# Sandwich kernel (attention plus gated FFN): scheduling of row-tiled side matmul blocks over three rotating PSUM banks

A Trainium2 kernel in raw Bass, reviewed for correctness before it was run.

## The reference

~~~python
import numpy as np
import jax
import jax.numpy as jnp
def _softmax(x, axis=-1):
    return jax.nn.softmax(x, axis=axis)
def _gelu(x):
    return jax.nn.gelu(x, approximate=True)
def _silu(x):
    return jax.nn.silu(x)
def _sigmoid(x):
    return jax.nn.sigmoid(x)
def _layernorm(x, axis=-1, eps=1e-05):
    m = jnp.mean(x, axis=axis, keepdims=True)
    v = jnp.var(x, axis=axis, keepdims=True)
    return (x - m) / jnp.sqrt(v + eps)
def _scatter_add(tgt, idx, src, axis=0):
    return tgt.at[idx].add(src)
def _segment_sum(src, seg, n):
    return jax.ops.segment_sum(src, seg, n)
kernel_name = 'mk_sandwich_d1_jaxref_r4_83e46d'
def setup_inputs(seed: int=0):
    np.random.seed(seed)
    _w = jnp.asarray
    def _L0_attn_setup():
        import jax, jax.numpy as jnp
        import numpy as np
        D_MODEL = 256
        NUM_HEADS = 16
        HEAD_DIM = D_MODEL // NUM_HEADS
        key = jax.random.key(seed)
        ks = jax.random.split(key, 5)
        B, S = (1, 1024)
        scale = 0.02
        return {'x': jax.random.normal(ks[0], (B, S, D_MODEL), dtype=jnp.float32), 'w_q': jax.random.normal(ks[1], (D_MODEL, D_MODEL), dtype=jnp.float32) * scale, 'w_k': jax.random.normal(ks[2], (D_MODEL, D_MODEL), dtype=jnp.float32) * scale, 'w_v': jax.random.normal(ks[3], (D_MODEL, D_MODEL), dtype=jnp.float32) * scale, 'w_o': jax.random.normal(ks[4], (D_MODEL, D_MODEL), dtype=jnp.float32) * scale}
    _L0_attn_in = _L0_attn_setup()
    def _L0_ffn_setup():
        import jax, jax.numpy as jnp
        import numpy as np
        DIM = 256
        def _reference_tuple_inner(x, W_r, W_k, W_v, mu_r, mu_k):
            B, T, C = x.shape
            x_prev = jnp.concatenate([jnp.zeros((B, 1, C), x.dtype), x[:, :-1, :]], axis=1)
            xr = mu_r * x + (1.0 - mu_r) * x_prev
            xk = mu_k * x + (1.0 - mu_k) * x_prev
            r = jax.nn.sigmoid(jnp.einsum('btc,dc->btd', xr, W_r))
            k = jnp.einsum('btc,dc->btd', xk, W_k)
            k_act = jnp.square(jax.nn.relu(k))
            out = r * jnp.einsum('btc,dc->btd', k_act, W_v)
            new_state = x[:, -1, :]
            return (out, new_state)
        key = jax.random.key(seed)
        ks = jax.random.split(key, 6)
        B, T, C = (8, 512, DIM)
        x = jax.random.normal(ks[0], (B, T, C), dtype=jnp.float32)
        s = 1.0 / np.sqrt(C)
        W_r = jax.random.uniform(ks[1], (C, C), jnp.float32, -s, s)
        W_k = jax.random.uniform(ks[2], (C, C), jnp.float32, -s, s)
        W_v = jax.random.uniform(ks[3], (C, C), jnp.float32, -s, s)
        mu_r = jax.random.uniform(ks[4], (C,), jnp.float32)
        mu_k = jax.random.uniform(ks[5], (C,), jnp.float32)
        return {'x': x, 'W_r': W_r, 'W_k': W_k, 'W_v': W_v, 'mu_r': mu_r, 'mu_k': mu_k}
    _L0_ffn_in = _L0_ffn_setup()
    _d = {'L0_attn_x': _L0_attn_in['x'], 'L0_attn_w_q': _L0_attn_in['w_q'], 'L0_attn_w_k': _L0_attn_in['w_k'], 'L0_attn_w_v': _L0_attn_in['w_v'], 'L0_attn_w_o': _L0_attn_in['w_o'], 'L0_ffn_W_r': _L0_ffn_in['W_r'], 'L0_ffn_W_k': _L0_ffn_in['W_k'], 'L0_ffn_W_v': _L0_ffn_in['W_v'], 'L0_ffn_mu_r': _L0_ffn_in['mu_r'], 'L0_ffn_mu_k': _L0_ffn_in['mu_k']}
    _x0 = _d['L0_attn_x']
    _d['L0_attn_x'] = jax.random.normal(jax.random.fold_in(jax.random.key(seed), 1), (8, 1024, 256), dtype=_x0.dtype)
    del _x0
    return _d
def reference(L0_attn_x, L0_attn_w_q, L0_attn_w_k, L0_attn_w_v, L0_attn_w_o, L0_ffn_W_r, L0_ffn_W_k, L0_ffn_W_v, L0_ffn_mu_r, L0_ffn_mu_k):
    def _L0_attn_ref(x, w_q, w_k, w_v, w_o):
        import jax, jax.numpy as jnp
        import numpy as np
        D_MODEL = 256
        NUM_HEADS = 16
        HEAD_DIM = D_MODEL // NUM_HEADS
        B, S, _ = x.shape
        q = x @ w_q.T
        k = x @ w_k.T
        v = x @ w_v.T
        q = q.reshape(B, S, NUM_HEADS, HEAD_DIM)
        k = k.reshape(B, S, NUM_HEADS, HEAD_DIM)
        v = v.reshape(B, S, NUM_HEADS, HEAD_DIM)
        scale = HEAD_DIM ** (-0.5)
        scores = jnp.einsum('bqhd,bkhd->bhqk', q, k) * scale
        weights = jax.nn.softmax(scores, axis=-1)
        out = jnp.einsum('bhqk,bkhd->bqhd', weights, v)
        concat = out.reshape(B, S, D_MODEL)
        return concat @ w_o.T
    def _L0_ffn_ref(x, W_r, W_k, W_v, mu_r, mu_k):
        import jax, jax.numpy as jnp
        import numpy as np
        DIM = 256
        def _reference_tuple_inner(x, W_r, W_k, W_v, mu_r, mu_k):
            B, T, C = x.shape
            x_prev = jnp.concatenate([jnp.zeros((B, 1, C), x.dtype), x[:, :-1, :]], axis=1)
            xr = mu_r * x + (1.0 - mu_r) * x_prev
            xk = mu_k * x + (1.0 - mu_k) * x_prev
            r = jax.nn.sigmoid(jnp.einsum('btc,dc->btd', xr, W_r))
            k = jnp.einsum('btc,dc->btd', xk, W_k)
            k_act = jnp.square(jax.nn.relu(k))
            out = r * jnp.einsum('btc,dc->btd', k_act, W_v)
            new_state = x[:, -1, :]
            return (out, new_state)
        return _reference_tuple_inner(x, W_r, W_k, W_v, mu_r, mu_k)[0]
    x = L0_attn_x
    x = x + _layernorm(_L0_attn_ref(_layernorm(x, axis=-1), L0_attn_w_q, L0_attn_w_k, L0_attn_w_v, L0_attn_w_o), axis=-1)
    x = x + _layernorm(_L0_ffn_ref(_layernorm(x, axis=-1), L0_ffn_W_r, L0_ffn_W_k, L0_ffn_W_v, L0_ffn_mu_r, L0_ffn_mu_k), axis=-1)
    return x
_drawn_inputs = setup_inputs
def setup_inputs(seed=0):
    import zlib
    import numpy as np
    out = dict(_drawn_inputs(seed))
    spreads = {}
    factors = {}
    for name, (base, spread) in spreads.items():
        noise = np.random.default_rng([zlib.crc32(name.encode()), seed]).standard_normal(out[name].shape)
        drawn = base * np.exp(spread * noise) if base else spread * noise
        out[name] = jnp.asarray(drawn.astype(out[name].dtype))
    for name, factor in factors.items():
        out[name] = (out[name] * factor).astype(out[name].dtype)
    return out
~~~

## The kernel before

This version failed with a data race:

~~~text
PsumBankConflict: PSUM bank conflict (core 0): PE WRITE(M0) and the earlier PE WRITE(M0) both use PSUM bank 5, partitions 0-31, and nothing orders them: the earlier instruction is PE instruction #1270 and engine PE is only synchronized with PE instructions through #1261. PSUM collision: two Tensor Engine matmuls from different row tiles (stationary operands at SBUF partitions 64 and 0, tiling mode 64x128) write the same PSUM bank quadrant (partitions 0-127 and 0-127) without ordering. The PE array runs different row tiles of one tiling mode concurrently; on trn2 this is NRT error 1004 (PSUM_COLLISION) at 4 or more fp32 columns per matmul and silently wrong sums at 1-2 columns. Order the two with a semaphore wait, or put them on different banks. (neuron-cc's scheduler fences such pairs, in a pass concourse does not run; Tile serializes the accesses to each PSUM bank.)
Prior Instruction I-11813 :  PE Matmult out=[dt.float32@M0_set+256:[[512, 128], [1, 256]]] in=[dt.float32r@WH_set+231168:[[3584, 64], [1, 256]], dt.float32r@cT1_set+66432:[[1024, 64], [1, 128]]] start_tensor_calc=False stop_tensor_calc=True tile_size=(64, 128) tile_position=(64, 0)  update:S[s_pe]++1
Current Instruction I-11824 :  PE Matmult out=[dt.float32@M0_set:[[512, 128], [1, 512]]] in=[dt.float32r@xnT0_set:[[2048, 64], [1, 512]], dt.float32r@WH_set:[[3584, 64], [1, 128]]] start_tensor_calc=True stop_tensor_calc=False tile_size=(64, 128) tile_position=(0, 0) 
~~~

~~~python
from contextlib import ExitStack
import collections
import itertools
import concourse.bass as bass
import numpy as np
from concourse import mybir
F32 = mybir.dt.float32
F32R = mybir.dt.float32r
BF16 = mybir.dt.bfloat16
I32 = mybir.dt.int32
ALU = mybir.AluOpType
ACT = mybir.ActivationFunctionType
AX = mybir.AxisListType
B, S, D, H = 8, 1024, 256, 16
EPS = 1e-5
SCALE = 0.25
RANGE = 40.0
TERMS = ((0, 0), (0, 1), (1, 0))
REST = "rest"
Q_RUNS = ((0, 0, 1), (1, 0, 2))
K_RUNS = ((0, 0, 2), (2, 0, 1))
ROWS, SHIFT = 50, 48
W_NAMES = ("wq", "wk", "wv", "wo", "wkf", "wvf", "wr")
class Engine:
    def __init__(self, sem):
        self.sem, self.n, self.queue = sem, 0, []
    def op(self, fn, *waits):
        self.n += 1
        self.queue.append((fn, waits, self.sem, 1))
        return (self.sem, self.n)
    def last(self):
        return (self.sem, self.n)
    def quiet(self, fn, *waits):
        self.queue.append((fn, waits, None, 0))
    def dma(self, fn, counter, *waits):
        counter[1] += 16
        self.queue.append((fn, waits, counter[0], 16))
        return (counter[0], counter[1])
def sandwich_kernel(nc, x, wpack, consts, out):
    with ExitStack() as ctx:
        def sb(name, shape, dt=F32):
            return ctx.enter_context(nc.sbuf_tensor(name, shape, dt))
        def sem(name):
            return ctx.enter_context(nc.semaphore(name))
        WH = sb("WH", [128, 7, 2, 256], F32R)
        WL = sb("WL", [128, 7, 2, 256], F32R)
        ident = sb("ident", [128, 128])
        mask = sb("mask", [128, 128])
        mu = sb("mu", [128, 4])
        ones = sb("ones", [128, 1])
        half = sb("half", [128, 8])
        xA = sb("xA", [128, 8, 256])
        xB = [sb(f"xB{i}", [128, 4, 256]) for i in range(2)]
        xnT = [sb(f"xnT{i}", [128, 2, 1024], F32R) for i in range(2)]
        A = sb("A", [128, 1024])
        Bf = [sb(f"B{i}", [128, 1024], F32R) for i in range(2)]
        C = [sb(f"C{i}", [128, 1024], F32R) for i in range(2)]
        Z = sb("Z", [128, 2, 516])
        CC = sb("CC", [128, 2, 16, 32])
        T = [sb(f"T{i}", [128, 512]) for i in range(2)]
        cT = [sb(f"cT{i}", [128, 1024], F32R) for i in range(2)]
        parts = [[sb(f"p{i}{j}", [128, 512])[:, :] for j in range(2)] for i in range(2)]
        parts.append([CC[:, :, :, :].rearrange("p m y r -> p (m y r)")[:, j * 512:j * 512 + 512] for j in range(2)])
        parts.append([Z[:, :, :].rearrange("p a b -> p (a b)")[:, j * 512:j * 512 + 512] for j in range(2)])
        scratch = [sb(f"scratch{i}", [128, 512]) for i in range(3)]
        QS = [sb(f"QS{i}", [128, 2, 1024], F32R) for i in range(4)]
        KS = [sb(f"KS{i}", [128, 2, 1024], F32R) for i in range(4)]
        PT = [sb(f"PT{i}", [128, 4, 512]) for i in range(2)]
        V = [sb(f"V{i}", [128, 8, 16, 17]) for i in range(2)]
        st = sb("st", [128, 8, 6])
        mv = sb("mv", [128, 8, 2])
        ve = sb("ve", [128, 8])
        rs1 = sb("rs1", [128, 8])
        sth = sb("sth", [128, 4, 6])
        mvh = sb("mvh", [128, 4, 2])
        veh = sb("veh", [128, 4])
        rsh = sb("rsh", [128, 4])
        rec = sb("rec", [128, 16])
        gsm = sb("gsm", [128, 8])
        carry = sb("carry", [128, 2])
        flag = sb("flag", [1, 1], I32)
        mx = sb("mx", [128, 32])
        PS = [ctx.enter_context(nc.psum_tensor(f"S{i}", [128, 2, 512], F32)) for i in range(2)]
        PO = ctx.enter_context(nc.psum_tensor("O", [128, 512], F32))
        PM = [ctx.enter_context(nc.psum_tensor(f"M{i}", [128, 512], F32)) for i in range(3)]
        pe, act, dve, pool = (Engine(sem(f"s_{n}")) for n in ("pe", "act", "dve", "pool"))
        sp = Engine(None)
        s_const = [sem("s_const"), 0]
        s_w = [[sem(f"s_w{i}"), 0] for i in range(4)]
        s_xa = [[sem(f"s_xa{i}"), 0] for i in range(2)]
        s_xb = [[sem(f"s_xb{i}"), 0] for i in range(2)]
        s_out = [[sem(f"s_out{i}"), 0] for i in range(2)]
        s_qk = [[sem(f"s_qk{i}"), 0] for i in range(4)]
        s_first = [[sem(f"s_first{i}"), 0] for i in range(2)]
        s_scr = [[sem(f"s_scr{i}"), 0] for i in range(4)]
        scr = nc.dram_tensor("scr", [2, 16, 2, 16, 1024], F32, kind="Internal").ap()
        scr_half = [nc.dram_tensor(f"scr{n}", [2, 8, 2, 16, 512], F32, kind="Internal").ap() for n in range(2)]
        stored, scr_read = {}, {}
        g_pe, g_dve, g_sp = sem("g_pe"), sem("g_dve"), sem("g_sp")
        state = {"xA_read": None, "qk_read": None, "ln1": {}}
        x_here = {}
        def load_xa(b):
            for g in range(2):
                x_here[b, g] = sp.dma(lambda e, g=g: e.dma_start(
                    xA[:, 4 * g:4 * g + 4, :], x[b, g * 512:g * 512 + 512, :].rearrange("(t p) c -> p t c", p=128)),
                    s_xa[g], state["xA_read"])
        load_xa(0)
        sp.dma(lambda e: e.dma_start(ident[:, :], consts[:, 0:128]), s_const)
        sp.dma(lambda e: e.dma_start(mask[:, :], consts[:, 128:256]), s_const)
        c_here = sp.dma(lambda e: e.dma_start(mu[:, :], wpack[:, 3584:3588]), s_const)
        stage = {}
        xb_flat = [xB[i][:, :, :].rearrange("p t c -> p (t c)") for i in range(2)]
        for dst, names in ((A, ("wq", "wk")), (xb_flat[0], ("wv", "wo")), (xb_flat[1], ("wkf", "wvf")),
                           (T[0], ("wr",))):
            n = W_NAMES.index(names[0])
            tok = sp.dma(lambda e, dst=dst, n=n, k=len(names): e.dma_start(
                dst[:, 0:512 * k], wpack[:, 512 * n:512 * (n + k)]), s_w[n // 2])
            for k, name in enumerate(names):
                stage[name] = (dst[:, 512 * k:512 * k + 512], tok)
        pool.op(lambda e: e.memset(ones[:, :], 1.0))
        half_set = pool.op(lambda e: e.memset(half[:, :], -0.5))
        rows_set = {}
        def shift_rows(i):
            for a in range(2):
                rows = slice(64 * a + 32, 64 * a + 64)
                t = pool.op(lambda e, rows=rows: e.memset(KS[i][rows, :, :].bitcast(F32), 1.0), pool.last())
                rows_set[i] = pool.op(lambda e, rows=rows: e.memset(QS[i][rows, :, :].bitcast(F32), 0.0), t)
        for i in range(2):
            v_ones = dve.op(lambda e, i=i: e.memset(V[i][:, :, :, 16:17], 1.0))
        po_set = dve.op(lambda e: e.memset(PO[:, :], 1.0))
        bank_free = [[], [], []]
        waiting, halfway = collections.deque(), collections.deque()
        tile = [[], []]
        now = [None, None]
        spent, due = [0.0, 0.0], [0.0]
        made = [0]
        resting = []
        class Block:
            def __init__(self, half, ready, done):
                self.half, self.ready, self.done = half, ready, done
                self.behind = 0.0
        def until_rest(work):
            for said in work or ():
                if said == REST:
                    resting.append(work)
                    return
        def put(a):
            cost, fn, waits = tile[a].pop(0)
            spent[a] += cost
            if tile[a]:
                pe.quiet(fn, *waits)
            else:
                now[a].token = pe.op(fn, *waits)
            if a == 0:
                for block in halfway:
                    block.behind += cost
            if not tile[a]:
                block, now[a] = now[a], None
                if a == 0:
                    halfway.append(block)
                else:
                    until_rest(block.done(block.bank, PM[block.bank], block.token))
        def begin(a, wait):
            if a == 0:
                if not waiting or len(halfway) > 1 or (halfway and now[1] is not None):
                    return False
                ready = waiting[0].ready()
                if ready is None:
                    return False
                block = waiting.popleft()
                block.bank = made[0] % 3
                made[0] += 1
                tile[0] = [(cost, fn, ()) for cost, fn in block.half(PM[block.bank], 0)]
                tile[0][0] = (*tile[0][0][:2], (*ready, *bank_free[block.bank]))
            else:
                if not halfway or not (halfway[0].behind > .3 or wait):
                    return False
                block = halfway.popleft()
                tile[1] = [(cost, fn, ()) for cost, fn in block.half(PM[block.bank], 1)]
                tile[1][0] = (*tile[1][0][:2], (block.token,))
            now[a] = block
            return True
        def pump(quota):
            due[0] += quota
            for a in range(2):
                spent[a] = max(spent[a], due[0] - 2 * quota)
            while True:
                stuck = 0
                for a in sorted(range(2), key=lambda a: spent[a]):
                    if not tile[a] and not begin(a, not tile[0]):
                        stuck += 1
                    elif spent[a] + tile[a][0][0] / 2 > due[0]:
                        stuck += 1
                    else:
                        put(a)
                        break
                if stuck == 2:
                    return
        def run_all():
            while waiting or halfway or tile[0] or tile[1] or resting:
                pump(10.0)
                again, resting[:] = resting[:], []
                for work in again:
                    until_rest(work)
        def rows_of(a):
            return slice(64 * a, 64 * a + 64)
        def feature_half(name, mt, moving):
            n = W_NAMES.index(name)
            def half(m, a):
                rows, out = rows_of(a), []
                for k, (c, (i, j)) in enumerate(itertools.product(range(2), TERMS)):
                    w = (WH, WL)[i][rows, n, c, mt * 128:mt * 128 + 128]
                    out.append((.216, lambda e, k=k, w=w, v=moving(j, c, rows): e.matmul(
                        m[:, :], w, v, start=(a == 0 and k == 0), stop=(a == 1 and k == 5))))
                return out
            return half
        def token_half(name, still):
            n = W_NAMES.index(name)
            def half(m, a):
                rows, out = rows_of(a), []
                for k, (t, c, (i, j)) in enumerate(itertools.product(range(2), range(2), TERMS)):
                    w = (WH, WL)[j][rows, n, c, :]
                    out.append((.117, lambda e, k=k, t=t, w=w, v=still(i, c, t, rows): e.matmul(
                        m[:, t * 256:t * 256 + 256], v, w, start=(a == 0 and k == 0),
                        stop=(a == 1 and k % 6 == 5), skip_group_check=True)))
                return out
            return half
        def turn_half(src):
            def half(m, a):
                rows = rows_of(a)
                return [(.109, lambda e, t=t: e.transpose(m[:, t * 128 + 64 * a:t * 128 + 64 * a + 64],
                                                          src(t, rows), ident[rows, rows])) for t in range(4)]
            return half
        scratch_free = [[], [], []]
        lent = [0]
        def borrow():
            k = lent[0] % 3
            lent[0] += 1
            return k, scratch[k], scratch_free[k]
        copier = ["act"]
        def side():
            return dve if copier[0] == "act" else pool
        def copy(dst, src, *waits):
            if copier[0] == "act":
                return act.op(lambda e: e.activation(dst, src, ACT.Copy), *waits)
            return dve.op(lambda e: e.tensor_copy(dst, src), *waits)
        v_ready = {}
        v_read = {}
        qk_ready, first_ready = {}, {}
        quad_done = {}
        part_read = [[], [], [], []]
        xnt_ready = {}
        ln1_r = {}
        def ln1_stats(b, g):
            ts = range(4 * g, 4 * g + 4)
            toks = [dve.op(lambda e, t=t: e.bn_stats(st[:, t, :], xA[:, t, :]), x_here[b, g]) for t in ts]
            for t, k in zip(ts, toks):
                d = dve.op(lambda e, t=t: e.bn_aggr(mv[:, t, :], st[:, t, :]), k)
            cols = slice(4 * g, 4 * g + 4)
            p = pool.op(lambda e, cols=cols: e.tensor_scalar(ve[:, cols], mv[:, cols, 1], EPS, None, ALU.add),
                        d, rows_set.get(3))
            ln1_r[g] = pool.op(lambda e, cols=cols: e.tensor_tensor(rs1[:, cols], ve[:, cols], half[:, cols],
                                                                    ALU.pow), p, half_set)
        def ln1_norm(b, g):
            for t in range(4 * g, 4 * g + 4):
                d = dve.op(lambda e, t=t: e.tensor_scalar(xA[:, t, :], xA[:, t, :], mv[:, t, 0:1],
                                                          rs1[:, t:t + 1], ALU.subtract, ALU.mult), ln1_r[g])
            state["ln1"][b, g] = d
        def p_turn(b, c, g):
            def ready():
                return (state["ln1"][b, g], c_here) if (b, g) in state["ln1"] else None
            def done(k, m, p):
                cols = slice(g * 512, g * 512 + 512)
                d = copy(xnT[0][:, c, cols], m[:, :], p, state["qk_read"])
                d = dve.op(lambda e: e.tensor_tensor(xnT[1][:, c, cols], m[:, :], xnT[0][:, c, cols].bitcast(F32),
                                                     ALU.subtract), d)
                bank_free[k] = [d]
                xnt_ready[b, c, g] = d
                state["xA_read"] = p
            return Block(turn_half(lambda t, rows: xA[rows, 4 * g + t, c * 128:c * 128 + 128]), ready, done)
        def xnt_of(b, g, *more):
            def ready():
                found = [xnt_ready.get((b, c, g)) for c in range(2)]
                return None if None in found else (*found, *(split_of[name] for name in more))
            return ready
        def p_qk(b, i, mt, n):
            cols = slice(n * 512, n * 512 + 512)
            def done(k, m, p):
                state["qk_read"] = p
                u = i if (b, mt, n) != (0, 0, 1) else 2 + i
                hi, lo = parts[u]
                h = copy(hi.bitcast(F32R), m[:, :], p, *part_read[u])
                d = dve.op(lambda e: e.tensor_tensor(lo.bitcast(F32R), m[:, :], hi, ALU.subtract), h)
                bank_free[k] = [d]
                for j in range(2):
                    dst = scr_half[n][i, :, j, :, :] if (b, mt) == (0, 0) else scr[i, 8 * mt:8 * mt + 8, j, :, cols]
                    tok = sp.dma(lambda e, j=j, dst=dst: e.dma_start(dst, parts[u][j]), s_scr[u],
                                 (h, d)[j], *scr_read.get(mt, []))
                part_read[u] = [tok]
                stored.setdefault((b, mt), {})[u] = tok
            return Block(feature_half(("wq", "wk")[i], mt, lambda j, c, rows: xnT[j][rows, c, cols]),
                         xnt_of(b, n, "wk"), done)
        def p_v(b, g):
            def still(i, c, t, rows):
                return xnT[i][rows, c, (2 * g + t) * 128:(2 * g + t) * 128 + 128]
            def done(k, m, p):
                d = copy(
                    V[b % 2][:, 2 * g:2 * g + 2, :, 0:16],
                    m[:, :].rearrange("p (t h r) -> p t h r", t=2, h=16), p, v_read.get(b - 2), v_ones)
                bank_free[k] = [d]
                v_ready[b, g] = d
                state["qk_read"] = p
            return Block(token_half("wv", still), xnt_of(b, g // 2, "wv"), done)
        def spread(b, qd, half=None):
            waits = [*stored[b, qd // 2].values(), quad_done.get((b - 1, qd)), rows_set[qd]]
            src, cols = scr, slice(0, 1024)
            if half is not None:
                src, cols = scr_half[half], slice(512 * half, 512 * half + 512)
            for i, (dst, runs) in enumerate(((QS, Q_RUNS), (KS, K_RUNS))):
                for a, (slot, j, n) in itertools.product(range(2), runs):
                    tok = sp.dma(lambda e, i=i, dst=dst, a=a, slot=slot, j=j, n=n: e.dma_start(
                        dst[qd][64 * a + 16 * slot:64 * a + 16 * (slot + n), :, cols].bitcast(F32),
                        src[i, 4 * qd + a:4 * qd + 4:2, j:j + n, :, :].rearrange("h j r n -> (j r) h n")),
                        s_first[qd] if half == 0 else s_qk[qd], *waits)
            if half == 0:
                first_ready[qd] = tok
            else:
                qk_ready[b, qd] = tok
                scr_read[qd // 2] = (scr_read.get(qd // 2, []) + [tok])[-2:]
        C32 = sb("C32", [32, 2, 128])
        R32 = sb("R32", [32, 2, 128])
        rows_ready = {}
        gen = [0]
        last_exp = {}
        def maxima(b, qd):
            n = gen[0]
            gen[0] += 1
            exps = list(last_exp.values())
            here = qk_ready[b, qd]
            def on_pe(e):
                for w_ in exps + [here, rows_set[qd]]:
                    e.wait_ge(w_[0], w_[1])
                for u in range(32):
                    a, p, qt = u // 16, u // 8 % 2, u % 8
                    rows = slice(64 * a, 64 * a + SHIFT)
                    if u >= 2:
                        e.wait_ge(g_dve, 35 * n + u - 1)
                    for kh in range(2):
                        ins = e.matmul(PS[u % 2][:, kh, :], QS[qd][rows, p, qt * 128:qt * 128 + 128],
                                       KS[qd][rows, p, kh * 512:kh * 512 + 512], start=True, stop=True)
                    ins.then_inc(g_pe, 1)
                e.wait_ge(g_dve, 35 * n + 32)
                e.transpose(PS[0][0:32, 0, 0:128], mx[:, 0:32], ident[:, :]).then_inc(g_pe, 1)
                e.wait_ge(g_dve, 35 * n + 35)
                e.wait_ge(g_sp, 64 * (n + 1))
            rows = C32
            tmp = R32
            def on_dve(e):
                for u in range(32):
                    e.wait_ge(g_pe, 33 * n + u + 1)
                    if u == 0 and n:
                        e.wait_ge(g_pe, 33 * n)
                    e.tensor_reduce(mx[:, u:u + 1], PS[u % 2][:, :, :], AX.XY, ALU.max).then_inc(g_dve, 1)
                e.wait_ge(g_pe, 33 * n + 33)
                if n:
                    e.wait_ge(g_sp, 64 * n)
                e.tensor_scalar(tmp[:, 0, :], PS[0][0:32, 0, 0:128], -1.0, None, ALU.mult).then_inc(g_dve, 1)
                e.wait_ge(g_dve, 35 * n + 33)
                e.tensor_copy(rows[:, 0, :].bitcast(F32R), tmp[:, 0, :]).then_inc(g_dve, 1)
                e.wait_ge(g_dve, 35 * n + 34)
                e.tensor_tensor(rows[:, 1, :].bitcast(F32R), tmp[:, 0, :], rows[:, 0, :], ALU.subtract)\
                    .then_inc(g_dve, 1)
            def on_sp(e):
                e.wait_ge(g_dve, 35 * n + 35)
                e.wait_ge(rows_set[qd][0], rows_set[qd][1])
                for a, t in itertools.product(range(2), range(2)):
                    at = 64 * a + SHIFT + t
                    e.dma_start(QS[qd][at:at + 1, :, :].bitcast(F32).rearrange("a p (q n) -> a (p q) n", n=128),
                                rows[16 * a:16 * a + 16, t, :]).then_inc(g_sp, 16)
            pe.queue.append((on_pe, "if", None, 0))
            dve.queue.append((on_dve, "if", None, 0))
            sp.queue.append((on_sp, "if", None, 0))
        exp_of, pv_of, s_of = {}, {}, {}
        steps = [(b, qd, hf, kt) for b in range(B) for hf in range(2) for qd in range(4) for kt in range(8)]
        tk = {"acc_free": po_set}
        def scores(i):
            b, qd, hf, kt = steps[i]
            if kt == 0 and (b, qd) not in rows_ready:
                rows_ready[b, qd] = True
                maxima(b, qd)
            for p in range(2):
                waits = [rows_set[qd], first_ready[qd] if b == 0 and qd < 2 else None]
                if (b, hf) != (0, 0) or qd > 1 or kt > 3:
                    waits.append(qk_ready[b, qd])
                if (i - 1, p) in exp_of:
                    waits.append(exp_of[i - 1, p])
                for a in range(2):
                    rows = slice(64 * a, 64 * a + ROWS)
                    fn = lambda e, p=p, a=a, rows=rows: e.matmul(
                        PS[p][:, a, :], KS[qd][rows, p, kt * 128:kt * 128 + 128],
                        QS[qd][rows, p, hf * 512:hf * 512 + 512], start=True, stop=True)
                    if a == 0:
                        pe.quiet(fn, *waits)
                    else:
                        s_of[i, p] = pe.op(fn)
                e_fn = lambda e, p=p: e.activation(PT[i % 2][:, 2 * p:2 * p + 2, :], PS[p][:, :, :], ACT.Exp,
                                                   scale=SCALE)
                exp_of[i, p] = act.op(e_fn, s_of[i, p], pv_of.get(i - 2))
                last_exp[p] = exp_of[i, p]
        def values(i):
            b, qd, hf, kt = steps[i]
            g = i // 8
            waits = [exp_of[i, 0], exp_of[i, 1], v_ready[b, kt // 2]]
            if kt == 0:
                waits.append(tk["acc_free"])
            for j in range(4):
                fn = lambda e, j=j: e.matmul(PO[32 * j:32 * j + 17, :], V[b % 2][:, kt, 4 * qd + j, :],
                                             PT[i % 2][:, j, :], start=(kt == 0), stop=(kt == 7))
                if j < 3:
                    pe.quiet(fn, *waits)
                    waits = []
                else:
                    pv_of[i] = pe.op(fn)
            v_read[b] = pv_of[i]
            quad_done[b, qd] = pv_of[i]
            if kt == 7:
                until_rest(quad(g, qd))
        def quad(g, qd):
            at, half = T[g % 2], qd % 2
            view = at[:, :].rearrange("p (y r) -> p y r", r=32)
            d = dve.op(lambda e: e.transpose(at[:, :], PO[:, :]), pv_of[8 * g + 7], tk.get(("T", g % 2)),
                       split_of["wr"])
            tk["acc_free"] = d
            if qd < 3:
                yield REST
            d = dve.op(lambda e: e.reciprocal(rec[:, :], view[:, :, 16]), d, tk.get("rec_read"))
            over = rec[:, :].unsqueeze(2).to_broadcast([128, 16, 16])
            d = dve.op(lambda e: e.tensor_tensor(CC[:, qd // 2, :, 16 * half:16 * half + 16], view[:, :, 0:16], over,
                                                 ALU.mult), d, tk.get("CC_read"), *part_read[2])
            tk["rec_read"] = tk["T", g % 2] = d
            if not half:
                return
            yield REST
            cols = slice(512 * (qd // 2), 512 * (qd // 2) + 512)
            d = dve.op(lambda e: e.transpose(at[:, :], CC[:, qd // 2, :, :].rearrange("p y r -> p (y r)")), d)
            tk["CC_read"] = d
            d = copy(cT[0][:, cols], at[:, :], d, tk.get("cT_read"))
            d = side().op(lambda e: e.tensor_tensor(cT[1][:, cols], at[:, :], cT[0][:, cols].bitcast(F32),
                                                    ALU.subtract), d)
            tk["T", g % 2] = tk["cT", g // 4, qd // 2] = d
        xb_ready = {}
        out_done = [None, None]
        def load_xb(u):
            b, hf = u // 2, u % 2
            xb_ready[u] = sp.dma(lambda e: e.dma_start(
                xB[hf][:, :, :], x[b, hf * 512:hf * 512 + 512, :].rearrange("(t p) c -> p t c", p=128)),
                s_xb[hf], out_done[hf], split_of["wr"])
        At = A[:, :].rearrange("p (t c) -> p t c", t=4)
        def have(*keys, more=(), queued=()):
            def ready():
                found = [tk.get(key) for key in keys]
                return None if None in found or not all(key in tk for key in queued) else (*found, *(split_of[name] for name in more))
            return ready
        def norm_stats(g, src, *ready):
            toks = [dve.op(lambda e, t=t: e.bn_stats(sth[:, 2 * g + t, :], src(t)), *ready) for t in range(2)]
            for t in range(2):
                d = dve.op(lambda e, t=t: e.bn_aggr(mvh[:, 2 * g + t, :], sth[:, 2 * g + t, :]), toks[t])
            ts = slice(2 * g, 2 * g + 2)
            p = pool.op(lambda e: e.tensor_scalar(veh[:, ts], mvh[:, ts, 1], EPS, None, ALU.add), d)
            r = pool.op(lambda e: e.tensor_tensor(rsh[:, ts], veh[:, ts], half[:, 0:2], ALU.pow), p)
            return r, d
        def normed(n, dst, src, *waits):
            return dve.op(lambda e: e.tensor_scalar(dst, src, mvh[:, n, 0:1], rsh[:, n:n + 1],
                                                    ALU.subtract, ALU.mult), *waits)
        def o_y(u, g):
            hf = u % 2
            def done(k, m, p):
                tk["cT_read"] = p
                r, d0 = norm_stats(g, lambda t: m[:, t * 256:t * 256 + 256], p)
                yield REST
                for t in range(2):
                    d = normed(2 * g + t, At[:, 2 * g + t, :], m[:, t * 256:t * 256 + 256], r, d0,
                               tk.get("A_free"))
                bank_free[k] = [d]
                ts = slice(2 * g, 2 * g + 2)
                q = side().op(lambda e: e.tensor_tensor(xB[hf][:, ts, :], xB[hf][:, ts, :], At[:, ts, :],
                                                        ALU.add), d, xb_ready[u])
                yield REST
                r, d0 = norm_stats(g, lambda t: xB[hf][:, 2 * g + t, :], q)
                yield REST
                for t in range(2):
                    n = 2 * g + t
                    d = normed(n, At[:, n, :], xB[hf][:, n, :], r, d0)
                tk["xn2", u, g] = d
            def still(i, c, t, rows):
                return cT[i][rows, c * 512 + (2 * g + t) * 128:c * 512 + (2 * g + t) * 128 + 128]
            return Block(token_half("wo", still), have(("cT", u, 0), ("cT", u, 1), more=("wr",)), done)
        def o_z(u, c):
            def done(k, m, p):
                tk["A_read"] = p
                d = copy(Z[:, c, 1:513], m[:, :], p, tk.get("Z_read"), *(part_read[3] if u == 0 else ()))
                bank_free[k] = [d]
                if u % 2 == 0:
                    d0 = dve.op(lambda e: e.memset(Z[:, c, 0:1], 0.0), tk.get("Z_read"))
                else:
                    d0 = dve.op(lambda e: e.tensor_copy(Z[:, c, 0:1], carry[:, c:c + 1]), tk["carry", c])
                tk["carry", c] = dve.op(lambda e: e.tensor_copy(carry[:, c:c + 1], Z[:, c, 512:513]), d, d0)
                tk["z", c] = [d, d0]
                if c:
                    yield from mix(u)
            return Block(turn_half(lambda t, rows: At[rows, t, c * 128:c * 128 + 128]),
                         have(("xn2", u, 0), ("xn2", u, 1)), done)
        def mix(u):
            lent_to = []
            def for_k(c):
                z, zp = Z[:, c, 1:513], Z[:, c, 0:512]
                cols = slice(c * 512, c * 512 + 512)
                k1, diff, f1 = borrow()
                d = dve.op(lambda e: e.tensor_tensor(diff[:, :], z, zp, ALU.subtract), *tk["z", c], *f1)
                k = dve.op(lambda e: e.scalar_tensor_tensor(
                    out=A[:, cols], in0=diff[:, :], scalar=mu[:, 2 + c:3 + c], in1=zp,
                    op0=ALU.mult, op1=ALU.add), d, tk["A_read"], c_here)
                d = copy(C[0][:, cols], A[:, cols], k, tk.get("C_read"))
                tk["xk", u, c] = side().op(lambda e: e.tensor_tensor(
                    C[1][:, cols], A[:, cols], C[0][:, cols].bitcast(F32), ALU.subtract), d)
                lent_to.append((k1, diff, k))
            def for_r(c, k1, diff, k):
                cols = slice(c * 512, c * 512 + 512)
                k = dve.op(lambda e: e.scalar_tensor_tensor(
                    out=diff[:, :], in0=diff[:, :], scalar=mu[:, c:c + 1], in1=Z[:, c, 0:512],
                    op0=ALU.mult, op1=ALU.add), k)
                tk["mixed", c] = k
                d = copy(Bf[0][:, cols], diff[:, :], k, tk.get("B_read"))
                d = dve.op(lambda e: e.tensor_tensor(Bf[1][:, cols], diff[:, :], Bf[0][:, cols].bitcast(F32),
                                                     ALU.subtract), d)
                scratch_free[k1] = [d]
                tk["xr", u, c] = d
            for c in range(2):
                yield REST
                for_k(c)
            for c in range(2):
                yield REST
                for_r(c, *lent_to[c])
        def o_k(u, mt):
            def done(k, m, p):
                k1, r, f1 = borrow()
                d = dve.op(lambda e: e.tensor_scalar(r[:, :], m[:, :], 0.0, None, ALU.max), p, *f1)
                bank_free[k] = [d]
                tk["sq", mt] = k1, r, side().op(lambda e: e.tensor_tensor(r[:, :], r[:, :], r[:, :], ALU.mult), d)
                if not mt:
                    return
                for t in range(2):
                    yield REST
                    part(t, p)
            def part(t, p):
                k1, r, q = tk["sq", t]
                cols = slice(t * 512, t * 512 + 512)
                d = copy(C[0][:, cols], r[:, :], q, p)
                d = dve.op(lambda e: e.tensor_tensor(C[1][:, cols], r[:, :], C[0][:, cols].bitcast(F32),
                                                     ALU.subtract), d)
                scratch_free[k1] = [d]
                tk["kact", u, t] = d
            return Block(feature_half("wkf", mt, lambda j, c, rows: C[j][rows, c * 512:c * 512 + 512]),
                         have(("xk", u, 0), ("xk", u, 1), more=("wkf",)), done)
        def sig_of(u, g):
            if u == 2 * B - 1:
                return PT[0][:, g, :]
            return Z[:, :, :].rearrange("p a b -> p (a b)")[:, g * 512:g * 512 + 512]
        def o_r(u, g):
            def done(k, m, p):
                tk["B_read"] = p
                sg = sig_of(u, g)
                z_free = [tk["mixed", 0], tk["mixed", 1], tk["carry", 0], tk["carry", 1]]
                if u == 2 * B - 1:
                    z_free = [pv_of[len(steps) - 1]]
                d = act.op(lambda e: e.activation(sg, m[:, :], ACT.Exp, scale=-1.0), p, *z_free)
                bank_free[k] = [d]
                yield REST
                d = dve.op(lambda e: e.tensor_scalar(sg, sg, 1.0, None, ALU.add), d)
                dve.op(lambda e: e.reciprocal(sg[:, 0:256], sg[:, 0:256]), d)
                yield REST
                tk["sig", u, g] = dve.op(lambda e: e.reciprocal(sg[:, 256:512], sg[:, 256:512]), d)
            def still(i, c, t, rows):
                return Bf[i][rows, c * 512 + (2 * g + t) * 128:c * 512 + (2 * g + t) * 128 + 128]
            return Block(token_half("wr", still), have(("xr", u, 0), ("xr", u, 1), more=("wr",)), done)
        def o_v(u, g):
            b, hf = u // 2, u % 2
            def done(k, m, p):
                tk["C_read"] = p
                cols = slice(g * 512, g * 512 + 512)
                d = dve.op(lambda e: e.tensor_tensor(A[:, cols], m[:, :], sig_of(u, g), ALU.mult), p,
                           tk["sig", u, g], tk["xk", u, 0], tk["xk", u, 1])
                bank_free[k] = [d]
                tk["Z_read"] = d
                r, d0 = norm_stats(g, lambda t: At[:, 2 * g + t, :], d)
                yield REST
                for t in range(2):
                    n = 2 * g + t
                    d = normed(n, At[:, n, :], At[:, n, :], r, d0)
                ts = slice(2 * g, 2 * g + 2)
                q = side().op(lambda e: e.tensor_tensor(xB[hf][:, ts, :], xB[hf][:, ts, :], At[:, ts, :], ALU.add),
                              d)
                tk["A_free"] = q
                if u == 2 * B - 1:
                    out_done[hf] = sp.dma(lambda e: e.dma_start(
                        out[b, hf * 512 + g * 256:hf * 512 + g * 256 + 256, :].rearrange("(t p) c -> p t c", p=128),
                        xB[hf][:, ts, :]), s_out[hf], q)
                elif g == 1:
                    out_done[hf] = sp.dma(lambda e: e.dma_start(
                        out[b, hf * 512:hf * 512 + 512, :].rearrange("(t p) c -> p t c", p=128),
                        xB[hf][:, :, :]), s_out[hf], q)
            def still(i, c, t, rows):
                return C[i][rows, c * 512 + (2 * g + t) * 128:c * 512 + (2 * g + t) * 128 + 128]
            return Block(token_half("wvf", still), have(("kact", u, 0), ("kact", u, 1), more=("wvf",), queued=(("sig", u, g),)), done)
        FIRST = "V2 V3 Q10 K10 Q11 K11"
        EVEN = "T00 T10 y0 y1 T01 T11 Q00 K00 z0 z1 Q01 K01 k0 k1 r0 r1 V0 v0 v1"
        ODD = "Q10 K10 y0 y1 Q11 K11 z0 z1 V1 V2 k0 k1 r0 r1 V3 v0 v1"
        QUOTA, FIRST_QUOTA = .68, 1.3
        LN1_AT = (2, 6, 13, 16)
        SPREAD_AT = (12, 18, 26)
        def block(b, u, word):
            at = [int(d) for d in word[1:]]
            if word[0] in "TQKV":
                if b == B:
                    return
                waiting.append(p_turn(b, *at) if word[0] == "T" else p_v(b, *at) if word[0] == "V" else
                               p_qk(b, "QK".index(word[0]), *at))
            elif u >= 0:
                waiting.append({"y": o_y, "z": o_z, "k": o_k, "r": o_r, "v": o_v}[word[0]](u, *at))
        def split_weights(names):
            for name in names:
                n = W_NAMES.index(name)
                src, here = stage[name]
                hi = WH[:, n, :, :].rearrange("p a b -> p (a b)")
                lo = WL[:, n, :, :].rearrange("p a b -> p (a b)")
                d = copy(hi, src, here)
                split_of[name] = dve.op(lambda e, lo=lo, src=src, hi=hi: e.tensor_tensor(lo, src, hi.bitcast(F32),
                                                                                      ALU.subtract), d)
        split_of = {}
        for g in range(2):
            ln1_stats(0, g)
        for g in range(2):
            ln1_norm(0, g)
        split_weights(["wq", "wk"])
        for i in range(2):
            shift_rows(i)
        for words in ("T00 T10", "Q00 K00 T01 T11"):
            for word in words.split():
                block(0, 0, word)
            run_all()
        spread(0, 0, 0)
        for word in ("Q01", "K01"):
            block(0, 0, word)
        run_all()
        spread(0, 0, 1)
        load_xa(1)
        spread(0, 1, 0)
        spread(0, 1, 1)
        for i in range(2, 4):
            shift_rows(i)
        m0, m1 = PM[0], PM[1]
        for n, m in ((0, m0), (1, m1)):
            for t in range(2):
                for k in range(2):
                    wt = stage[("wq", "wk")[n]][0][:, k * 256 + t * 128:k * 256 + t * 128 + 128]
                    fn = lambda e, m=m, t=t, k=k, wt=wt: e.matmul(m[:, t * 128:t * 128 + 128], wt, wt,
                                                                  start=(k == 0), stop=(k == 1))
                    last = pe.op(fn, stage["wq"][1], *bank_free[0], *bank_free[1])
        ks, temp, fs = borrow()
        gram = temp[:, 0:256]
        for t in range(2):
            d = dve.op(lambda e, t=t: e.tensor_tensor(gram[:, t * 128:t * 128 + 128],
                                                      m0[:, t * 128:t * 128 + 128], mask[:, :], ALU.mult),
                       last, c_here, *fs)
        d = dve.op(lambda e: e.tensor_tensor(temp[:, 256:512], m1[:, 0:256], gram, ALU.mult), d)
        d = dve.op(lambda e: e.tensor_reduce(gsm[:, 0:2], temp[:, 256:512].rearrange("p (t n) -> p t n", t=2),
                                             AX.X, ALU.add), d)
        last = pe.op(lambda e: e.matmul(m0[:, 0:2], mask[:, :], gsm[:, 0:2], start=True, stop=True), d)
        lim = (RANGE / (SCALE * D)) ** 2
        d = dve.op(lambda e: e.tensor_scalar(gsm[:, 2:4], m0[:, 0:2], lim, None, ALU.is_lt), last)
        last = pe.op(lambda e: e.matmul(m1[0:1, 0:2], ones[:, :], gsm[:, 2:4], start=True, stop=True),
                     d, half_set)
        d = dve.op(lambda e: e.tensor_reduce(gsm[0:1, 4:5], m1[0:1, 0:2], AX.X, ALU.add), last)
        flagged = dve.op(lambda e: e.tensor_scalar(flag[0:1, 0:1], gsm[0:1, 4:5], 255.5, None, ALU.is_lt), d)
        bank_free[0], bank_free[1], scratch_free[ks] = [flagged], [flagged], [flagged]
        split_weights(["wv"])
        for word in ("V0", "V1"):
            block(0, 0, word)
        run_all()
        copier[0] = "dve"
        scores(0)
        for u in range(2 * B):
            b, hf = u // 2, u % 2
            if u == 0:
                for word in FIRST.split():
                    block(0, -1, word)
            for word in (EVEN, ODD)[hf].split():
                block(b + 1, u - 1, word)
            for s in range(32):
                i = 32 * u + s
                if i + 1 < len(steps):
                    scores(i + 1)
                if s == 0 and u > 0:
                    load_xb(u - 1)
                pump(FIRST_QUOTA if u == 0 and s < 8 else QUOTA)
                values(i)
                again, resting[:] = resting[:], []
                for work in again:
                    until_rest(work)
                if u == 0 and 3 <= s < 7:
                    split_weights([W_NAMES[s]])
                if (u, s) == (0, 9):
                    spread(0, 2)
                    spread(0, 3)
                if u == 0 and s in (2, 3, 4, 5):
                    (ln1_stats, ln1_norm)[s % 2](1, s // 2 - 1)
                if b + 2 < B and (hf, s) == (0, 20):
                    load_xa(b + 2)
                if hf == 1 and s in LN1_AT and b + 2 < B:
                    k = LN1_AT.index(s)
                    (ln1_stats, ln1_norm)[k % 2](b + 2, k // 2)
                if b + 1 < B and hf == 1 and s in SPREAD_AT:
                    spread(b + 1, SPREAD_AT.index(s))
            if b + 1 < B and hf == 1:
                spread(b + 1, 3)
        load_xb(2 * B - 1)
        copier[0] = "act"
        for word in "y0 y1 z0 z1 k0 k1 r0 r1 v0 v1".split():
            block(B, 2 * B - 1, word)
        run_all()
        program = ctx.enter_context(nc.Block())
        def play(e, eng):
            reg = None
            waited = {}
            for fn, waits, sm, by in eng.queue:
                if isinstance(waits, str):
                    if reg is None:
                        e.wait_ge(flagged[0], flagged[1])
                        reg = e.value_load(flag[0:1, 0:1], min_val=0, max_val=1)
                    with e.If(reg):
                        fn(e)
                    continue
                need = {}
                for wt in waits:
                    if wt is not None:
                        key = wt[0].name
                        if need.get(key, (None, 0))[1] < wt[1]:
                            need[key] = wt
                for key, wt in need.items():
                    if waited.get(key, 0) < wt[1]:
                        waited[key] = wt[1]
                        e.wait_ge(wt[0], wt[1])
                ins = fn(e)
                if sm is not None:
                    ins.then_inc(sm, by)
        @program.sync
        def _(e):
            play(e, sp)
            for c in s_scr:
                e.wait_ge(c[0], c[1])
            for hf in range(2):
                e.wait_ge(s_out[hf][0], s_out[hf][1])
        @program.gpsimd
        def _(e):
            play(e, pool)
        @program.scalar
        def _(e):
            play(e, act)
        @program.vector
        def _(e):
            play(e, dve)
        @program.tensor
        def _(e):
            play(e, pe)
def kernel(**inputs):
    import numpy as _np
    import concourse.bacc as _bacc
    from concourse import mybir as _mybir
    from concourse.bass_utils import run_bass_kernel_spmd as _run
    def rows(a, order=_np.arange(256)):
        return _np.ascontiguousarray(_np.asarray(a).T[order].reshape(2, 128, 256).transpose(1, 0, 2)).reshape(128, 512)
    names = ["L0_attn_w_q", "L0_attn_w_k", "L0_attn_w_v", "L0_attn_w_o", "L0_ffn_W_k", "L0_ffn_W_v",
             "L0_ffn_W_r"]
    mus = [_np.asarray(inputs[n]).reshape(2, 128).T for n in ("L0_ffn_mu_r", "L0_ffn_mu_k")]
    turned = _np.arange(256).reshape(2, 2, 4, 16).transpose(0, 2, 1, 3).reshape(256)
    packed = [rows(inputs[n], turned) if n == "L0_attn_w_o" else rows(inputs[n]) for n in names]
    wpack = _np.ascontiguousarray(_np.concatenate(packed + mus, axis=1))
    p = _np.arange(128)
    consts = _np.concatenate([(p[:, None] == p[None, :]), (p[:, None] // 16 == p[None, :] // 16)],
                             axis=1).astype(_np.float32)
    arrays = {"x_dram": _np.ascontiguousarray(inputs["L0_attn_x"]), "w_dram": wpack, "c_dram": consts}
    nc = _bacc.Bacc("TRN2", target_bir_lowering=False, num_devices=1, dynamic_dma_scratch_size=256)
    args = [nc.dram_tensor(n, a.shape, _mybir.dt.from_np(a.dtype), kind="ExternalInput").ap()
            for n, a in arrays.items()]
    args.append(nc.dram_tensor("out_dram", (B, S, D), _mybir.dt.float32, kind="ExternalOutput").ap())
    sandwich_kernel(nc, *args)
    r = _run(nc, [arrays], core_ids=[0])
    return _np.asarray(r.results[0]["out_dram"])
~~~

## The change

Side work (transposes, projections, FFN matmuls) is cut into blocks. Each block has two 64-row halves that share one of three PSUM banks and are interleaved with the attention steps on the Tensor engine. The change marks a bank as taken when a block begins. The next block on that bank is held back until the earlier block's `done` has recorded the instruction that last reads the bank. A block whose evacuation is spread over several steps can then no longer have its bank handed out with an old release token.

~~~diff
--- before.py
+++ after.py
@@ -163,16 +163,17 @@
         def begin(a, wait):
             if a == 0:
                 if not waiting or len(halfway) > 1 or (halfway and now[1] is not None):
                     return False
-                ready = waiting[0].ready()
-                if ready is None:
+                ready, free = waiting[0].ready(), bank_free[made[0] % 3]
+                if ready is None or free is None:
                     return False
                 block = waiting.popleft()
                 block.bank = made[0] % 3
+                bank_free[block.bank] = None
                 made[0] += 1
                 tile[0] = [(cost, fn, ()) for cost, fn in block.half(PM[block.bank], 0)]
-                tile[0][0] = (*tile[0][0][:2], (*ready, *bank_free[block.bank]))
+                tile[0][0] = (*tile[0][0][:2], (*ready, *free))
             else:
                 if not halfway or not (halfway[0].behind > .3 or wait):
                     return False
                 block = halfway.popleft()
~~~

## The check

The check is the build for the chip, then a run in the instruction-level simulator with its race detector on. The run must end, and the outputs must be finite and agree with the reference within bounds. The ways it can end:

A. it passes
B. a data race: two accesses to the same memory (SBUF, PSUM or DRAM) that nothing orders, a PSUM bank conflict among them
C. a semaphore race: a wait that different increments can meet, or an increment or clear that is not ordered with a wait and can change what the wait sees
D. deadlock or hang: instructions wait on each other for ever, whether the build finds the cycle, the simulator stops, or the run times out
E. NaN or inf turns up in an output or on the way
F. wrong values: finite, but they differ from the reference by more than the check allows
G. a read of memory that was never written or still holds another tile's data, or an access out of bounds
H. the build refuses the kernel: no space, an operand or instruction that the hardware rules do not allow, or a check of the builder such as low-precision accumulation
I. the chip stops the program with an error

## The review, before the run

**The reported conflict.** The two instructions decode to `o_y(u,1)`'s last second-half matmul (cT1, column 896) and a first-half `wq` matmul of Q00. `o_y` yields REST before `bank_free[k] = [d]`, so Q00 picked up an old token. Now `bank_free[block.bank] = None` is set at begin, and `free is None` refuses the bank. The token finally stored is a DVE read of the bank that itself follows `p`. The PE wait on it therefore orders row tile 0 after row tile 64, as the Trainium skill's PSUM page requires. This is closed.

**Does every `done` release its bank?** `p_turn`, `p_qk`, `p_v`, `o_z`, `o_k`, `o_r` and `o_v` set it before any REST, and `o_y` sets it after one. The gram code unpacks `*bank_free[0]` only after `run_all()`, so it never sees None. Safe.

**Stall or endless build loop.** REST work resumes at the end of the same step, so a refusal lasts at most one pump. The credit clamp is two quotas, so almost nothing is lost. EVEN costs about 20.2 and ODD about 21.3, against 21.8 per unit. K11 is built near step 14 of an odd unit, before `SPREAD_AT` 26. V3 is built before it is read. Safe.

**Halves within a block.** The second half waits `(block.token,)`. Safe.

**Other buffers.** Z, A, C, Bf, cT, xB and scr have waits that cover each reuse. `sig_of` for the last unit moves to PT[0] behind the last `pv_of`. Safe.

**Scratch tiles: least trust.** `borrow()` has the same weakness that the change repairs for banks. It hands out `scratch_free[k]` even if the previous borrower has not yet released the tile.

There is one borrow in the gram code, then four per unit: `for_k(0)`, `for_k(1)`, `o_k(0)`, `o_k(1)`. Unit n takes indices 4n+1 to 4n+4. With three tiles, `o_k(1)` always gets the tile holding `diff` for c=0. That tile is released only in `for_r(0)`.

In the main loop, z1 finishes in pump s and `for_r(0)` is built at the end of step s+2. k0 can start only in pump s+2. At .68 per pump, k1 (2.6 in total with k0) cannot finish there. This is ordered by pacing alone.

The tail uses `run_all()` with `pump(10.0)`:
- Pump 1 does y0 and y1; `xn2` exists after iteration 3.
- Pump 4 does z0 and z1. The end of 4 builds `for_k(0)`; the end of 5 builds `for_k(1)`, so both `xk` keys exist.
- Pump 6 has ample credit, and the banks of y1 and z0 are free. Both k0 and k1 run to completion.
- `o_k(1)` borrows index 64, tile 1. Index 61, the c=0 `diff`, is also tile 1. Its relu and its square (`side()` is now DVE) overwrite `diff`.
- The end of 6 builds `for_r(0)`, which reads `diff` and waits only on `k`, the older `for_k(0)` token.

The DVE square writes scratch1, and the very next DVE instruction reads it with no wait on that square. The Trainium skill's VectorE page says the pipeline drain does not make a same-engine read-after-write safe. This code waits on DVE's own semaphore for such pairs elsewhere, for example `e.wait_ge(g_dve, 35 * n + 33)`. The race detector should stop here. If it accepted same-engine order, the last 512 tokens would still get a wrong receptance. `for_r(0)` would also overwrite the squared activation before `part(1)` reads it, giving wrong values.

The earlier run stopped around unit 2, so this tail had never been simulated.

**Numerics elsewhere.** The three-term fp32r split and the eps handling are consistent. No NaN source was found.

Chances: A 8%, B 73%, C 1%, D 2%, E 1%, F 12%, G 1%, H 2%, I 0%.

Forecast: B

## The result

The version failed with a data race.

~~~text
RaceCondition: Single-core race (core 0)
READ(scratch1) without proper synchronization with prior op WRITE(scratch1) which is DVE instruction #1743, but this READ is only synchronized with DVE instructions through #1742.
Prior Instruction I-9713 : DVE TensorTensor wait:S[s_dve]>=1742 out=[dt.float32@scratch1_set:[[512, 128], [1, 512]]] in=[dt.float32@scratch1_set:[[512, 128], [1, 512]], dt.float32@scratch1_set:[[512, 128], [1, 512]]] op=AluOpType.mult  update:S[s_dve]++1
Current Instruction I-9714 : DVE TensorScalarPtr out=[dt.float32@scratch1_set:[[512, 128], [1, 512]]] in=[dt.float32@scratch1_set:[[512, 128], [1, 512]], dt.float32@mu_set:[[4, 128], [1, 1]], dt.float32@Z_set:[[1032, 128], [1, 512]]] op0=AluOpType.mult reverse0=False op1=AluOpType.add reverse1=False apply_transpose=False is_tensor_scalar_addr=False is_scalar_tensor_tensor=True is_tensor_tensor_scan=False negate_second_output=False  update:S[s_dve]++1
~~~

## The repair

A later version passed the same check. Against the failing version:

~~~diff
--- before.py
+++ after.py
@@ -237,7 +237,8 @@
         def borrow():
             k = lent[0] % 3
             lent[0] += 1
-            return k, scratch[k], scratch_free[k]
+            free, scratch_free[k] = scratch_free[k], None
+            return k, scratch[k], free
         copier = ["act"]
         def side():
             return dve if copier[0] == "act" else pool
@@ -562,7 +563,7 @@
                 scratch_free[k1] = [d]
                 tk["kact", u, t] = d
             return Block(feature_half("wkf", mt, lambda j, c, rows: C[j][rows, c * 512:c * 512 + 512]),
-                         have(("xk", u, 0), ("xk", u, 1), more=("wkf",)), done)
+                         have(("xk", u, 0), ("xk", u, 1), more=("wkf",), queued=(("xr", u, mt),)), done)
         def sig_of(u, g):
             if u == 2 * B - 1:
                 return PT[0][:, g, :]
~~~

## Which parts matter

Each of these was run through the same check:

- only the part of the repair at lines 565 to 565 (from `have(("xk", u, 0), ("xk", u, 1), more=("wkf",)), done)`) of the failing version: passed the check

## Why

**The lines.** `borrow()` ends with `return k, scratch[k], scratch_free[k]`. It hands out a tile whether or not its current user has released it. The list it returns may still hold the release token of the borrower before that one. The other half of the fault is `o_k`'s readiness, `have(("xk", u, 0), ("xk", u, 1), more=("wkf",))`. It asks only that `for_k` was built for both columns, not that `for_r` was.

**Which tile.** The gram code makes borrow 0. Each unit n then makes four: `for_k(0)`, `for_k(1)`, `o_k(0)` and `o_k(1)`, numbered 4n+1 to 4n+4. With `k = lent[0] % 3`, `o_k(1)` always gets the tile that holds `diff` of `for_k(0)` in the same unit. That `diff` is released only in `for_r(0)`, after its last read.

**Which trip.** The prior write in the message is a DVE `mult` on scratch1. `side()` returns `dve` only while `copier[0]` is "act", and FFN blocks meet that setting only in the tail. Unit 15 uses borrows 61 to 64. Both 61 and 64 are tile 1, so the write is `o_k(15, 1)`'s square. A unit 14 block left over would not fit, because its `o_k(1)` is borrow 60, tile 0. The reading instruction takes `mu` and `Z` at offset 0, so it is `for_r(0)`.

**Order of events.**
- `run_all()` grants `pump(10.0)` per pass, but resumes resting work only one step per pass.
- `mix` builds `for_k(0)`, then `for_k(1)`, and rests before `for_r(0)`. Both `xk` keys now exist.
- The next pump runs k0 and k1 to completion. `o_k(1)` borrows tile 1 with an older token and writes the relu and the square into it.
- Only then does `mix` resume. `for_r(0)` waits on `k`, the older `for_k(0)` token, and reads `diff[:, :]`.

The relu is DVE #1742, which the square waits on, and the square is #1743. I-9714 follows directly and nothing makes it wait for #1743. That is the message.

**The change under review.** It covers the PSUM banks only and does not touch `borrow()`. The reported stop is not a bank conflict, and the change stays in the version that passed.

**The repair.** `queued=(("xr", u, mt),)` makes `o_k(u, mt)` start only after `for_r(mt)` is built. `for_r` sets `scratch_free[k1] = [d]` just before `tk["xr", u, c] = d`. By the time `o_k(1)` borrows, the returned list therefore holds the last read of `diff`, and the relu waits on it through `*f1`. This cures the build order as well as the wait. The run of this part alone passed, so it is sufficient for this check.

The change in `borrow()` is not needed for the check. It replaces a lent tile's list with None, so an early borrow would fail at `*f1` while the program is built instead of racing. Alone, it adds no ordering; that version was not run. The guard for `mt` 0 is stricter than `o_k(0)`'s own tile requires, since borrow 4n+3 reuses the previous unit's `o_k(1)` tile (the gram tile in unit 0).

**Not settled.** No run compares output values for the failing version. A guard on `o_k(1)` alone, keyed on `("xr", u, 0)`, was not run. That the main loop stays clear of the overlap rests on pacing: .68 per step against about 2.6 per stream for k0 and k1.

## On a chip

Yes. By the code, unit 15's `diff` has already been replaced by the squared relu when `for_r(0)` reads it, so the last 512 tokens of the last batch get a wrong receptance even if DVE ran strictly in order; `for_r(0)` then overwrites what `part(1)` reads. The Trainium skill's VectorE page adds that a same-engine read right after a write, with no semaphore, can return stale data; no chip run is shown.

## The review in hindsight

The review was right, and down to the instruction pair. What decided it was carrying the question the change answers for banks over to the next shared resource: `borrow()` "hands out `scratch_free[k]` even if the previous borrower has not yet released the tile." It then counted borrows modulo 3, giving 61 and 64 on tile 1, and traced `pump(10.0)` separately from the .68 pacing of the main loop. It predicted that the DVE square would be followed at once by the read in `for_r(0)`, which is what I-9713 and I-9714 show.

One small limit: the absolute pump numbers in the tail assume that no main-loop block or quad work is left over. The run confirms the relative order, not those numbers. The conclusion needs only the relative order.

## What to carry to other kernels

When a change fixes a rotating resource that was handed out before its holder recorded a release, look for every other allocator in the code with the same shape; here the scratch tiles had it too. Where a release is recorded by deferred work, check that the next user's readiness requires this work to have been built, not only its input data to exist, and that the next user's first access then waits on the token so recorded. Trace each driver loop by itself: an overlap that small quotas keep away can appear in a tail that grants a large quota per pass.
